# A change to a kernel

A Trainium2 kernel in raw Bass. Each change is traced through the code before it is run; then its result is given, and at the end why.

## The inputs

From the reference program:

~~~python
kernel_name = 'mk_macaron_d2_jaxref_r8_1c71b8'
~~~

The reference program's inputs, by name, type and shape:

~~~text
L0_attn_x: float32 [4, 512, 128]
L0_attn_wq: float32 [128, 128]
L0_attn_bq: float32 [128]
L0_attn_wk: float32 [128, 128]
L0_attn_bk: float32 [128]
L0_attn_wv: float32 [128, 128]
L0_attn_bv: float32 [128]
L0_attn_wo: float32 [128, 128]
L0_attn_bo: float32 [128]
L0_attn_rot_cos: float32 [512, 4]
L0_attn_rot_sin: float32 [512, 4]
L0_ffn_k0: bool [256, 512]
L0_ffn_k1: bool [512, 512]
L0_ffn_k2: bool [512, 128]
L0_ffn_s0: float32 []
L0_ffn_s1: float32 []
L0_ffn_s2: float32 []
L1_attn_W_write: float32 [128, 128]
L1_attn_W_read: float32 [128, 128]
L1_attn_W_beta: float32 [8, 128]
L1_attn_decay: float32 [8]
L1_ffn_Wqkv: float32 [6, 128, 3072]
L1_ffn_q_scale: float32 [6, 64]
L1_ffn_k_scale: float32 [6, 64]
L1_ffn_Wo: float32 [6, 1024, 128]
L1_ffn_ln_g: float32 [6, 128]
L1_ffn_ln_b: float32 [6, 128]
L1_ffn_W1: float32 [6, 128, 682]
L1_ffn_b1: float32 [6, 682]
L1_ffn_W2: float32 [6, 341, 128]
L1_ffn_b2: float32 [6, 128]
~~~

## The kernel

This version passes the check below. Parts that the changes do not touch are left out, as marked.

~~~python
from contextlib import ExitStack
import numpy as np
import concourse.bass as bass
from concourse import mybir
P = 128
F32 = mybir.dt.float32
BF16 = mybir.dt.bfloat16
U8 = mybir.dt.uint8
I32 = mybir.dt.int32
ALU = mybir.AluOpType
ACT = mybir.ActivationFunctionType
AXX = mybir.AxisListType.X
BATCH, SEQ, DIM = 4, 512, 128
TOKENS = BATCH * SEQ
TILES = SEQ // P
PER = BATCH * TILES
EPS = 1e-5
DEPTH, HEADS, DH, WIN = 6, 16, 64, 32
# ... lines 19 to 22 left out
KEYS = 2 * WIN
# ... lines 24 to 36 left out
NORMS = 2 * HEADS + TILES
# ... lines 38 to 45 left out
        self.col = EDGE + SPAN * self.g + self.t * P
# ... lines 47 to 50 left out
        self.col = EDGE + SPAN * self.g
class Step:
    def __init__(self, run, i, k):
        self.k, self.run, self.i = k, run, i
        self.T, self.A, self.B, self.C, self.D = [self.tile(age) for age in range(5)]
# ... lines 56 to 60 left out
    def rows(self, at):
# ... lines 62 to 92 left out
def spread(ap, axis, shape):
    return ap.unsqueeze(axis).broadcast_to(shape)
# ... lines 95 to 101 left out
def windowed_layers(nc, run, sem, Z, consts, dram):
# ... lines 103 to 107 left out
    with ctx:
        def sb(name, shape, dt=F32):
            return ctx.enter_context(nc.sbuf_tensor(f"{tag}_{name}", shape, dt))
# ... lines 111 to 152 left out
        act_sq, act_tq, act_tk, act_xt, act_pt = sem("act_sq"), sem("act_tq"), sem("act_tk"), sem("act_xt"), sem("act_pt")
# ... lines 154 to 200 left out
        def _(pe):
# ... lines 202 to 216 left out
            def scores(B):
# ... lines 218 to 221 left out
                for p in range(PAIRS):
                    for w in range(WINS):
                        col = B.t * P + w * WIN
                        for h in range(2):
                            rows = slice(DH * h, DH * h + DH)
# ... lines 227 to 236 left out
            def gather(C, half, bank):
                for v in range(2):
                    w = 2 * half + v
                    for h in range(2):
                        rows = slice(h * KEYS, (h + 1) * KEYS)
# ... lines 242 to 253 left out
            def merge(layer, parity, quarter):
# ... lines 255 to 258 left out
                rows = slice(DH * (quarter % 2), DH * (quarter % 2) + DH)
# ... lines 260 to 365 left out
            def step(s):
                T, A, B, C, D = s.T, s.A, s.B, s.C, s.D
# ... lines 368 to 424 left out
        def _(act):
# ... lines 426 to 447 left out
            def step(s):
                T, B, C, D = s.T, s.B, s.C, s.D
# ... lines 450 to 505 left out
        def _(dve):
# ... lines 507 to 535 left out
            def step(s):
                T, A, B, C, D = s.T, s.A, s.B, s.C, s.D
# ... lines 538 to 550 left out
                if s.down:
                    f = s.down
                    dve.wait_ge(pe_down, f.m + 1)
                    for half, at in ((lower, f.col), (upper, f.col + 1)):
                        rows = Z[half, at:at + SEQ]
# ... lines 556 to 558 left out
                if s.y:
                    f = s.y
                    dve.wait_ge(pe_y, D.n + 1)
                    for half, at in ((lower, f.col), (upper, f.col + 1)):
                        rows = Z[half, at:at + SEQ]
# ... lines 564 to 619 left out
        def _(pool):
# ... lines 621 to 631 left out
            def add(T, B, which, turned_out):
# ... lines 633 to 637 left out
            def invert_roots(chain, bc):
                pool.wait_ge(dve_guess, chain + 1)
                y = bits[:].bitcast(F32)
                for k in range(NEWTONS):
# ... lines 642 to 650 left out
                    if bc and k == NEWTONS - 1:
                        rows = slice(2 * HEADS, NORMS)
# ... lines 653 to 663 left out
            def step(s):
                T, A, B, C = s.T, s.A, s.B, s.C
# ... lines 666 to 686 left out
def rotary_tables():
# ... lines 688 to 693 left out
    both = lambda a, b: np.concatenate([a, b], -1)
    cos, sin = np.cos(freqs), np.sin(freqs)
    rows = []
    for s in (8.0 * scale, 1.0 / scale):
        rows.append([both(cos * s, cos * s), both(-sin * s, sin * s)])
    rows = np.array(rows).astype(np.float32)
    rows = rows.reshape(2, 2, TILES, P, DH).transpose(3, 0, 1, 2, 4)
# ... lines 701 to 721 left out
    out.update(w_1=w1, w_2=w2.reshape(depth, FFB, P, DIM).transpose(0, 2, 1, 3), vec=np.concatenate(cols, -1))
# ... lines 723 to 726 left out
GROUPS = DIM // D0
# ... lines 728 to 730 left out
KB = SEQ // P
# ... lines 732 to 741 left out
        ps = ctx.enter_context(nc.psum_tensor(f"{tag}_ps", [P, 5, SEQ], F32))
# ... lines 743 to 792 left out
        def sb(name, shape, dt=F32):
            return ctx.enter_context(nc.sbuf_tensor(f"{tag}_{name}", shape, dt))
# ... lines 795 to 798 left out
        ps = ctx.enter_context(nc.psum_tensor(f"{tag}_ps", [P, 8, SEQ], F32))
# ... lines 800 to 869 left out
    last = (J0 - 1) * QPAIRS
# ... lines 871 to 878 left out
def mixed_attention(nc, tag, XT, xn, consts, dram):
    ident, one = consts["ident"], consts["one"]
    with ExitStack() as ctx:
        def sb(name, shape, dt=F32):
            return ctx.enter_context(nc.sbuf_tensor(f"{tag}_{name}", shape, dt))
# ... lines 884 to 896 left out
        V = sb("V", [P, BATCH, H0, KB, D0 + 1])
# ... lines 898 to 904 left out
        ps = ctx.enter_context(nc.psum_tensor(f"{tag}_ps", [P, 8, SEQ], F32))
# ... lines 906 to 908 left out
        pe_ring, dve_ring, pe_st, act_e = [sem(n) for n in ("pe_ring", "dve_ring", "pe_st", "act_e")]
# ... lines 910 to 927 left out
        def _(pe):
# ... lines 929 to 931 left out
            for which in range(2):
                for g in range(GROUPS):
                    for r in range(QUADS):
                        col = which * GROUPS + g
# ... lines 936 to 949 left out
            for bh in range(BATCH * H0):
                for q in range(QUADS):
                    last = nc.tensor.matmul(
                        ps[32 * q:32 * q + 32, 0:V_BANKS, :].rearrange("p a (h d) -> p (a h) d", d=KB * D0)[:, bh, :],
                        xn[:, bh * TOK:(bh + 1) * TOK], w_v[:, :, q, :], start=True, stop=True,
                        skip_group_check=True)
# ... lines 956 to 1042 left out
        def _(dve):
# ... lines 1044 to 1071 left out
            for s in range(MIX_STEPS):
# ... lines 1073 to 1088 left out
                if at == 0 and 0 <= u < UNITS:
                    dve.wait_ge(pe_ring, n + 1)
# ... lines 1091 to 1095 left out
                    if u >= J0 and u % J0 == 0:
                        dve.wait_ge(pe_ring, ring_rows(u // J0 - 1) + 1)
# ... lines 1098 to 1101 left out
                if at == 0 and 0 <= u < UNITS and u % J0 == J0 - 1:
                    dve.wait_ge(pe_ring, n + 1)
# ... lines 1104 to 1106 left out
                if at == 0 and 0 <= u < UNITS and u % J0 == J0 - 1:
                    dve.wait_ge(pe_ring, n + 1)
                    cols = XT[:, u // J0 * SEQ:(u // J0 + 1) * SEQ].rearrange("p (t g) -> p g t", g=GROUPS)
                    nc.vector.scalar_tensor_tensor(cols, ps[:, n % RING, :].rearrange("p (g t) -> p g t", t=TOK),
                                                   b_o[:, 0:1], cols, ALU.add, ALU.add).then_inc(dve_ring, 1)
# ... lines 1112 to 1116 left out
def mixed_weights(i):
    A = lambda n: np.asarray(i[f"L0_attn_{n}"])
    rows = lambda v: np.broadcast_to(v.reshape(1, -1), (P, v.size))
# ... lines 1120 to 1132 left out
CH, HD = 64, 8
DD = DIM // HD
HQ, HALVES = 4, 2
SUB = 32
NT = TOKENS // P
# ... lines 1138 to 1147 stand in the diff
        assert name == "XT"
        return len(USES) * b - 1
    at = USES.index(name)
# ... lines 1151 to 1158 stand in the diff
    c64, c32 = np.arange(CH), np.arange(SUB)
    d = c64[None, :] - pos[:, None]
    d32 = c32[None, :] - i32[:, None]
    head = p // SUB
    low = lambda i, j: (i == j + 1) & (i % 2 == 1)
    def level(s):
        i, j = c64[None, :], pos[:, None]
# ... lines 1166 to 1173 stand in the diff
def delta_weights(i):
    A = lambda n: np.asarray(i[f"L1_attn_{n}"])
    f = lambda parts: np.ascontiguousarray(np.concatenate([np.asarray(x, np.float32) for x in parts], 1))
    decay = A("decay")
    head = np.arange(P) // SUB
    by_hr = decay.reshape(2, HQ).T.reshape(1, -1)
    w_read = np.zeros((2, HQ, SUB, DIM), np.float32)
# ... lines 1181 to 1187 left out
def delta_memory(nc, tag, XT, xn, consts, weights):
    ident = consts["ident"]
    d_w, d_tab, fetched = weights
    with ExitStack() as ctx:
        def sb(name, shape, dt=F32):
            return ctx.enter_context(nc.sbuf_tensor(f"{tag}_{name}", shape, dt))
        def sem(name):
            return ctx.enter_context(nc.semaphore(f"{tag}_{name}"))
        tab, at = {}, 0
# ... lines 1197 to 1205 left out
        decT = E[:, HD * CH:HD * CH + 2 * CH].rearrange("p (q i) -> p q i", q=2)
        at = HD * CH + 2 * CH
        dec = E[:, at:at + 2 * HD].rearrange("p (k h) -> p k h", k=2)
# ... lines 1209 to 1215 stand in the diff
        wkbT = sb("wkbT", [P, 2, BATCH, SEQ])
        R = sb("R", [P, NT, HD, SUB])
        rk_pad = R
        wk_dw = sb("wk_dw", [P, NT, HD, SUB])
        N_T = sb("N_T", [P, 2, HQ, 2, TILES, CH])
        attnT = sb("attnT", [P, 2, HQ, 2, TILES, CH])
        M_T = sb("M_T", [P, 2, HQ, 2, TILES, CH])
        sq = M_T[:].rearrange("p k h q t j -> p (k h q t j)")[:, 0:TOKENS]
        T = sb("T", [P, HQ, 2, TILES, SUB])
        TT = sb("TT", [P, 2, HQ, 2, TILES, SUB])
        V = sb("V", [P, 2, 2, 2, TILES, SUB])
# ... lines 1227 to 1229 left out
        U = sb("U", [P, TILES, HD * DD + DD])
        S = sb("S", [P, 2, 2, HQ, SUB])
        kv = sb("kv", [P, 2, HQ * DD])
        oT = sb("oT", [P, 2, SEQ])
        ps = ctx.enter_context(nc.psum_tensor(f"{tag}_ps", [P, 8, 512], F32))
        mk = lambda names: [sem(n) for n in names.split()]
        cleared, pe_x, act_sq, dve_sum, act_root, dve_norm, dve_rk = mk("cleared pe_x act_sq dve_sum act_root dve_norm dve_rk")
        pe_beta, act_beta, pe_bt, act_bt, act_rate, dve_arg, dve_tab = mk("pe_beta act_beta pe_bt act_bt act_rate dve_arg dve_tab")
        pe_rk, act_rk, pe_wk, dve_wk, pe_v, dve_r, pool_wkb = mk("pe_rk act_rk pe_wk dve_wk pe_v dve_r pool_wkb")
        pe_g, dve_n, dve_t0, dve_at, pool_m, pool_t, pool_rd, pool_xn = mk("pe_g dve_n dve_t0 dve_at pool_m pool_t pool_rd pool_xn")
        pe_ring, dve_v, act_t, dve_tt = mk("pe_ring dve_v act_t dve_tt")
        act_x1, dve_x1, dve_y2, act_x2, dve_x2, act_xt = mk("act_x1 dve_x1 dve_y2 act_x2 dve_x2 act_xt")
        pe_s1, act_u, act_oi, pe_s2, dve_kv, dve_s, dve_o, pe_y, dve_y = mk("pe_s1 act_u act_oi pe_s2 dve_kv dve_s dve_o pe_y dve_y")
        block = ctx.enter_context(nc.Block())
        def bank(b, name, r):
            return ps[:, 2 * (ring_use(b, name) % 2) + r, :]
        def pair(b, name):
            k = 2 * (ring_use(b, name) % 2)
            return ps[:, k:k + 2, :].rearrange("p r c -> p (r c)")
        @block.tensor
        def _(pe):
# ... lines 1251 to 1293 left out
            def keys(b, q, hr, at, n):
                return rkT[group(hr), q, b, at:at + n]
            def keys_beta(b, q, hr, at, n):
                return wkbT[group(hr), q, b, at:at + n]
            def gram_turned(b, t, q):
                for hr in range(HQ):
                    for c in range(2):
                        at = t * P + c * CH
                        last = nc.tensor.matmul(ps[CH * c:CH * c + CH, 4 + hr, (q * TILES + t) * CH:(q * TILES + t + 1) * CH],
                                                keys(b, q, hr, at, CH), keys_beta(b, q, hr, at, CH),
                                                start=True, stop=True, skip_group_check=True)
                return last
            def gram_blocks(b, t, q):
# ... lines 1307 to 1320 stand in the diff
                for hr in range(HQ):
                    for c in range(2):
                        at = t * P + c * CH
                        last = nc.tensor.matmul(ps[CH * c:CH * c + CH, 4 + hr, (q * TILES + t) * CH:(q * TILES + t + 1) * CH],
                                                keys(b, q, hr, at, CH), rkT[group(hr), q, b, 1 + at:1 + at + CH],
                                                start=True, stop=True, skip_group_check=True)
# ... lines 1327 to 1332 left out
                        last = nc.tensor.matmul(bank(b, "X1", t // 2)[g, (t % 2 * HD + h) * SUB:(t % 2 * HD + h + 1) * SUB],
                                                TT[g, b % 2, hr, q, t, :], R[g, b * TILES + t, h, :],
                                                start=True, stop=True, skip_group_check=True)
# ... lines 1336 to 1341 left out
                        last = nc.tensor.matmul(bank(b, "Y2", t // 2)[dst, (t % 2 * HD + h) * SUB:(t % 2 * HD + h + 1) * SUB],
                                                N_T[src, b % 2, hr, q, t, SUB:2 * SUB], X[src, t, h, :],
                                                start=True, stop=True, skip_group_check=True)
# ... lines 1345 to 1350 left out
                        last = nc.tensor.matmul(bank(b, "X2", t // 2)[g, (t % 2 * HD + h) * SUB:(t % 2 * HD + h + 1) * SUB],
                                                TT[g, b % 2, hr, q, t, :], Y[g, t, h, :],
                                                start=True, stop=True, skip_group_check=True)
                return last
            def solve_and_gram(b, nxt):
                if nxt is not None:
                    pe.wait_ge(pool_wkb, nxt + 1)
                    pe.wait_ge(dve_r, nxt + 1)
                    if nxt == 1:
                        pe.wait_ge(dve_r, BATCH)
                    elif nxt > 1:
                        pe.wait_ge(dve_y, nxt - 1)
                        pe.wait_ge(dve_o, CHUNKS * (nxt - 1))
                    for t in range(TILES):
                        for q in range(2):
# ... lines 1366 to 1372 stand in the diff
                            last = first_half(b, t, q)
                    last.then_inc(pe_ring, 1)
                if nxt is not None:
                    pe.wait_ge(dve_n, nxt + 1)
                    for t in range(TILES):
                        for q in range(2):
                            last = gram_blocks(nxt, t, q)
                    last.then_inc(pe_g, 1)
                if b is not None:
                    pe.wait_ge(act_x1, b + 1)
                    pe.wait_ge(dve_x1, b + 1)
                    for t in range(TILES):
                        for q in range(2):
# ... lines 1386 to 1392 stand in the diff
                    last.then_inc(pe_g, 1)
                if b is not None:
                    pe.wait_ge(dve_y2, 2 * b + 2)
# ... lines 1396 to 1398 left out
                    last.then_inc(pe_ring, 1)
            def turn_solution(b):
# ... lines 1401 to 1405 left out
                        last = nc.tensor.transpose(bank(b + 1, "XT", q)[:, t * P:(t + 1) * P],
                                                   X[:, t, q * HQ:(q + 1) * HQ, :].rearrange("p h d -> p (h d)"), ident[:])
                last.then_inc(pe_ring, 1)
            def state_step(b, n):
                t, rows = n // 2, slice(CH * (n % 2), CH * (n % 2) + CH)
                pe.wait_ge(dve_s, CHUNKS * b + n + 1)
                if n == 0:
                    pe.wait_ge(act_xt, b + 1)
# ... lines 1414 to 1416 left out
                if b or n:
                    pe.wait_ge(dve_o, CHUNKS * b + n)
                for q in range(2):
# ... lines 1420 to 1436 stand in the diff
                        last = nc.tensor.matmul(ps[group(hr), 7, q * CH:(q + 1) * CH], U[rows, t, h * DD:h * DD + SUB],
                                                attnT[rows, b % 2, hr, q, t, :], start=True, stop=True, skip_group_check=True)
                last.then_inc(pe_s2, 1)
            def output(b):
                pe.wait_ge(dve_o, CHUNKS * (b + 1))
# ... lines 1442 to 1448 stand in the diff
                        if part == 0:
                            turn_reads(other + 1)
                        elif part == 2:
                            turn_writes(other + 1)
# ... lines 1453 to 1524 stand in the diff
            solve_and_gram(None, 0)
            for b in range(BATCH):
                levels(b)
                solve_and_gram(b, b + 1 if b + 1 < BATCH else None)
            turn_solution(BATCH - 1)
            for n in range(CHUNKS):
# ... lines 1531 to 1534 left out
        def _(act):
# ... lines 1536 to 1541 left out
            nc.scalar.activation(rates[:], tab["rates"], ACT.Sigmoid).then_inc(act_rate, 1)
            act.wait_ge(pe_beta, 1)
            nc.scalar.activation(beta[:].rearrange("p t h -> p (t h)"), ps[:, 4, 0:NT * HD], ACT.Sigmoid).then_inc(act_beta, 1)
            for k in range(2 * BATCH):
                act.wait_ge(pe_bt, k + 1)
                nc.scalar.activation(wkbT[:, k % 2, k // 2, :], ps[:, 5 + k % 3, :], ACT.Sigmoid).then_inc(act_bt, 1)
            def take_reads(b):
                act.wait_ge(pe_rk, b + 1)
                nc.scalar.activation(rkT[:, :, b, 1:SEQ + 1], ps[:, 4:6, :], ACT.Copy).then_inc(act_rk, 1)
# ... lines 1551 to 1555 left out
            def take_values(b, n):
                rows = slice(CH * (n % 2), CH * (n % 2) + CH)
                act.wait_ge(pe_s1, CHUNKS * b + n + 1)
                act.wait_ge(cleared, 4)
                nc.scalar.activation(U[rows, n // 2, 0:HD * DD], ps[rows, 4, 0:HD * DD], ACT.Copy).then_inc(act_u, 1)
                if n == 0 and b:
# ... lines 1562 to 1599 stand in the diff
                g = group(0)
                nc.scalar.activation(X[g].rearrange("p t h j -> p (t h j)"), pair(b, "X1")[g], ACT.Copy).then_inc(act_x1, 1)
                act.wait_ge(pe_ring, ring_use(b, "X2") + 1)
                g = group(1)
                nc.scalar.activation(X[g].rearrange("p t h j -> p (t h j)"), pair(b, "X2")[g], ACT.Copy).then_inc(act_x2, 1)
            take_turned(BATCH - 1)
            for n in range(CHUNKS):
                take_values(BATCH - 1, n)
        @block.vector
        def _(dve):
# ... lines 1610 to 1619 left out
            for b in range(BATCH):
                nc.vector.tensor_tensor(rk_pad[:, b * TILES:(b + 1) * TILES].rearrange("p t h d -> p (t h) d")[:, :, 0:DD],
                                        ps[:, b, :].rearrange("p (g d) -> p g d", d=DD),
                                        spread(rinv[:, b * 32:(b + 1) * 32], 2, [P, 32, DD]), ALU.mult).then_inc(dve_rk, 1)
            dve.wait_ge(act_rate, 2)
            hr_rate, h_rate, p_rate = rates[:, 0:HD], rates[:, HD:2 * HD], rates[:, 2 * HD:]
            nc.vector.tensor_tensor(decays, spread(tab["dist"], 1, [P, HD, CH]), spread(hr_rate, 2, [P, HD, CH]),
                                    ALU.mult).then_inc(dve_arg, 1)
            nc.vector.tensor_tensor(decT, spread(tab["pos_row"], 1, [P, 2, CH]), spread(p_rate, 2, [P, 2, CH]),
                                    ALU.mult).then_inc(dve_arg, 1)
            nc.vector.tensor_tensor(dec, spread(tab["pos"], 2, [P, 2, HD]), spread(h_rate, 1, [P, 2, HD]),
                                    ALU.mult).then_inc(dve_arg, 1)
# ... lines 1632 to 1635 left out
            nc.vector.scalar_tensor_tensor(nbdec[:], beta[:], -1.0, spread(dec[:, 0, :], 1, [P, NT, HD]),
                                           ALU.mult, ALU.mult).then_inc(dve_tab, 1)
            nc.vector.tensor_tensor(LT[:], decays, spread(tab["neg_strict"], 1, [P, HD, CH]), ALU.mult).then_inc(dve_tab, 1)
# ... lines 1639 to 1650 stand in the diff
                wk = ps[:, 6:8, :].rearrange("p a (t h d) -> p (a t) h d", h=HD, d=SUB)
                nc.vector.tensor_tensor(wk_dw[:, tiles].rearrange("p t h d -> p t (h d)"),
                                        ps[:, 6:8, :].rearrange("p a (t x) -> p (a t) x", t=2),
                                        spread(decW[:], 1, [P, TILES, HD * SUB]), ALU.mult).then_inc(dve_wk, 1)
                nc.vector.tensor_tensor(R[:, tiles].rearrange("p t h d -> p (t h) d")[:, :, 0:DD],
                                        ps[:, 6:8, :].rearrange("p a (g d) -> p (a g) d", d=SUB)[:, :, 0:DD],
                                        spread(nbdec[:, tiles].rearrange("p t h -> p (t h)"), 2, [P, TILES * HD, DD]),
                                        ALU.mult).then_inc(dve_wk, 1)
            def take_v(b):
                tiles = slice(b * TILES, (b + 1) * TILES)
                dve.wait_ge(pe_v, b + 1)
                nc.vector.tensor_tensor(R[:, tiles].rearrange("p t h d -> p (t h) d")[:, :, DD:2 * DD],
                                        ps[:, 4, :].rearrange("p (g d) -> p g d", d=DD),
                                        spread(beta[:, tiles].rearrange("p t h -> p (t h)"), 2, [P, TILES * HD, DD]),
                                        ALU.mult).then_inc(dve_r, 1)
            def take_gram_turned(b):
                dve.wait_ge(pe_g, 3 * b + 1)
                nc.vector.tensor_tensor(N_T[:, b % 2].rearrange("p h q t j -> p (h q) t j"),
                                        ps[:, 4:8, :].rearrange("p h (q t j) -> p (h q) t j", q=2, t=TILES),
# ... lines 1670 to 1680 stand in the diff
                                        ps[:, 4:8, :].rearrange("p h (q t j) -> p (h q) t j", q=2, t=TILES),
                                        spread(LW[:], 2, [P, HD, TILES, CH]), ALU.mult).then_inc(dve_at, 1)
            def first_state(b):
                nc.vector.tensor_copy(S[:, 0, :, :, 0:DD],
                                      spread(tab["one_block"].rearrange("p (h d) -> p h d", d=DD), 1, [P, 2, HQ, DD])).then_inc(dve_s, 1)
            def next_state(b, n):
                dve.wait_ge(pe_s2, CHUNKS * b + n + 1)
                if n < CHUNKS - 1:
                    nc.vector.tensor_tensor(kv[:], ps[:, 5, 0:2 * 64].rearrange("p (q x) -> p q x", q=2),
                                            spread(tab["blocks"], 1, [P, 2, HQ * DD]), ALU.mult).then_inc(dve_kv, 1)
                    dve.wait_ge(dve_kv, (CHUNKS - 1) * b + n + 1)
                    dve.wait_ge(dve_s, CHUNKS * b + n + 1)
                    for q in range(2):
                        last = nc.vector.scalar_tensor_tensor(S[:, (n + 1) % 2, q, :, 0:DD], S[:, n % 2, q, :, 0:DD],
                                                              total[:, q:q + 1], kv[:, q].rearrange("p (h d) -> p h d", d=DD),
                                                              ALU.mult, ALU.add)
                    last.then_inc(dve_s, 1)
                dve.wait_ge(act_oi, CHUNKS * b + n + 1)
                nc.vector.tensor_tensor(oT[:, :, n * CH:(n + 1) * CH], oT[:, :, n * CH:(n + 1) * CH],
                                        ps[:, 7, 0:2 * CH].rearrange("p (q t) -> p q t", q=2), ALU.add).then_inc(dve_o, 1)
            def add_output(b):
                dve.wait_ge(pe_y, b + 1)
# ... lines 1703 to 1709 stand in the diff
                        if part == 2:
                            take_writes(other + 1)
# ... lines 1712 to 1753 stand in the diff
            take_gram_blocks(0)
            take_gram_reads(0)
            for b in range(BATCH):
# ... lines 1757 to 1760 left out
                dve.wait_ge(pe_ring, ring_use(b, "X1") + 1)
                g = group(2)
                nc.vector.tensor_copy(X[g].rearrange("p t h j -> p (t h j)"), pair(b, "X1")[g]).then_inc(dve_x1, 1)
                if more:
                    take_gram_blocks(b + 1)
                dve.wait_ge(pe_ring, ring_use(b, "Y2") + 1)
                for c in range(2):
                    g = group(2 * c + 1)
                    nc.vector.tensor_tensor(Y[g].rearrange("p t h j -> p (t h j)"), pair(b, "Y2")[g],
                                            R[g, b * TILES:(b + 1) * TILES].rearrange("p t h j -> p (t h j)"),
                                            ALU.add).then_inc(dve_y2, 1)
                if more:
                    take_gram_reads(b + 1)
                dve.wait_ge(pe_ring, ring_use(b, "X2") + 1)
                g = group(3)
                nc.vector.tensor_copy(X[g].rearrange("p t h j -> p (t h j)"), pair(b, "X2")[g]).then_inc(dve_x2, 1)
# ... lines 1777 to 1782 left out
        def _(pool):
            nc.gpsimd.memset(rk_pad[:], 0.0).then_inc(cleared, 1)
            nc.gpsimd.memset(rkT[:, :, :, 0:1], 0.0).then_inc(cleared, 1)
            nc.gpsimd.memset(U[:], 0.0).then_inc(cleared, 1)
            nc.gpsimd.memset(S[:], 0.0).then_inc(cleared, 1)
            pool.wait_ge(cleared, 4)
            def scale_writes(b):
                pool.wait_ge(act_rk, b + 1)
                pool.wait_ge(act_bt, 2 * b + 2)
                nc.gpsimd.tensor_tensor(wkbT[:, :, b, :], wkbT[:, :, b, :], rkT[:, :, b, 0:SEQ], ALU.mult).then_inc(pool_wkb, 1)
            def mask_level(b, l):
                if l == 0:
                    pool.wait_ge(dve_n, b + 1)
                if l >= 2:
                    pool.wait_ge(pe_ring, ring_use(b, f"W{l - 2}") + 1)
                elif b:
                    pool.wait_ge(pe_ring, ring_use(b - 1, f"W{l + 2}") + 1)
                nc.gpsimd.tensor_tensor(M_T[:, l % 2].rearrange("p h q t j -> p (h q t) j"),
                                        N_T[:, b % 2].rearrange("p h q t j -> p (h q t) j"),
                                        spread(tab["levT"][:, l * CH:(l + 1) * CH], 1, [P, HQ * 2 * TILES, CH]),
                                        ALU.mult).then_inc(pool_m, 1)
            def unit_diagonal(b):
                eye = spread(tab["ident32"], 1, [P, HQ * 2 * TILES, SUB])
                for k, M in enumerate((T[:], TT[:, b % 2])):
                    pool.wait_ge(dve_t0, 4 * b + 2 * k + 2)
                    M = M.rearrange("p h q t j -> p (h q t) j")
                    nc.gpsimd.tensor_tensor(M, M, eye, ALU.add).then_inc(pool_t, 1)
            def decay_reads(b):
                pool.wait_ge(pe_g, 3 * b + 2)
                pool.wait_ge(act_rate, 3)
                for q in range(2):
                    last = nc.gpsimd.tensor_tensor(wkbT[:, q, b, :].rearrange("p (c i) -> p c i", i=CH),
                                                   rkT[:, q, b, 1:SEQ + 1].rearrange("p (c i) -> p c i", i=CH),
                                                   spread(decT[:, q, :], 1, [P, CHUNKS, CH]), ALU.mult)
                last.then_inc(pool_rd, 1)
            scale_writes(0)
            for b in range(BATCH):
# ... lines 1820 to 1828 left out
                if b == 0:
                    scale_writes(3)
                    for k in range(BATCH):
                        cols = slice(k * SEQ, (k + 1) * SEQ)
                        nc.gpsimd.tensor_tensor(XT[:, cols], XT[:, cols], xn[:, cols], ALU.add).then_inc(pool_xn, 1)
                decay_reads(b)
def half_sum(nc, run, added, XT, ZT, fetch=()):
    with nc.Block() as block:
# ... lines 1837 to 1841 left out
        def _(dve):
            for half, at in ((slice(0, 64), EDGE), (slice(64, P), EDGE + 1)):
                x = XT[half, :].rearrange("p (b t) -> p b t", b=BATCH)
                z = ZT[half, at:at + BATCH * SPAN].rearrange("p (b t) -> p b t", b=BATCH)[:, :, 0:SEQ]
                nc.vector.scalar_tensor_tensor(x, z, 0.5, x, ALU.mult, ALU.add).then_inc(added, 1)
            dve.wait_ge(added, 2 * run + 2)
def build(nc, dram, out):
    with ExitStack() as ctx:
        def sb(name, shape, dt=F32):
            return ctx.enter_context(nc.sbuf_tensor(name, shape, dt))
        XT, ZT = sb("XT", [P, TOKENS]), sb("ZT", [P, TOKENS + 2 * P])
# ... lines 1853 to 1885 left out
        layer_norm(nc, 3, norm_sems, XT, ZT, consts, shifted=True)
# ... lines 1887 to 1891 left out
        layer_norm(nc, 5, norm_sems, XT, ZT, consts, shifted=True)
# ... lines 1893 to 1904 left out
    for part in (sign_weights, mixed_weights, delta_weights, layer_weights):
# ... lines 1906 to 1913 left out
~~~

## The check

Each version is built for the chip and then run in the instruction-level simulator with its race detector on. The run must end, and the outputs must be finite and agree with the reference within bounds. A version can fail by a data race, a semaphore race, a deadlock, NaN or inf, wrong values, a read of memory that it has not written, or a refusal by the build. The simulator fills memory that was never written with NaN and refuses most reads of bytes that still belong to an earlier tile.

## Change 1, to the kernel above

~~~diff
--- before.py
+++ after.py
@@ -1138,10 +1138,11 @@
 CHUNKS = SEQ // CH
 LEVELS = (2, 4, 8, 16)
 NL = len(LEVELS)
-SHIFTS = (1, 2, 1, 2, 0)
-USES = ("W0", "XT", "T0", "TT0", "W1", "T1", "TT1", "W2", "T2", "TT2", "W3", "TT3", "X1", "Y2", "X2")
-SCAN_AT, OUT_AT = 3, 20
-TAB = dict(dist=64, neg_strict=64, incl=64, lev0=SUB, lev0T=SUB, levT=NL * CH, ident32=SUB, pos_row=CH, pos=2,
+USES = ("W0", "XT", "T0", "W1", "T1", "W2", "T2", "W3", "T3", "X1", "Y2", "X2")
+PLACES = [("T0", k) for k in (1, 2, 3)] + [
+    (f"{m}{l}", k) for l in (1, 2, 3) for m, ks in (("W", (1, 3)), ("T", range(4))) for k in ks]
+OUT_AT = 2 * CHUNKS + 1
+TAB = dict(dist=64, neg_strict=64, incl=64, lev0=SUB, levT=NL * CH, ident32=SUB, pos_row=CH, pos=2,
            blocks=HQ * DD, one_block=HQ * DD, keep=2, rates=2 * HD + 2)
 def ring_use(b, name):
     if b == BATCH:
@@ -1151,8 +1152,10 @@
     return at - (at > 1) if b == 0 else len(USES) * b - 1 + at
 def group(a):
     return slice(SUB * a, SUB * a + SUB)
-def shift(level, r, a):
-    return a ^ SHIFTS[level] if r else a
+def traded(r, a):
+    return a ^ 2 * r
+def place(product, quarter):
+    return PLACES.index((product, quarter)) if (product, quarter) in PLACES else None
 def delta_tables():
     p = np.arange(P)
     pos, i32 = p % CH, p % SUB
@@ -1166,8 +1169,7 @@
         return (i // SUB == j // SUB) & (i // (2 * s) == j // (2 * s)) & (i // s % 2 == 1) & (j // s % 2 == 0)
     cols16 = np.arange(HQ * DD)
     own = head[:, None] == cols16[None, :] // DD
-    return [np.maximum(d, 0), -1.0 * (d > 0), d >= 0, -1.0 * low(i32[:, None], c32[None, :]),
-            -1.0 * low(c32[None, :], i32[:, None])] + [level(s) for s in LEVELS] + [
+    return [np.maximum(d, 0), -1.0 * (d > 0), d >= 0, -1.0 * low(i32[:, None], c32[None, :])] + [level(s) for s in LEVELS] + [
             d32 == 0, np.broadcast_to(c64[None, :] + 1, (P, CH)), np.stack([pos + 1, CH - 1 - pos], 1),
             own, own & (i32[:, None] - DD == cols16[None, :] % DD),
             np.stack([i32 < DD, i32 >= DD], 1)]
@@ -1209,7 +1211,7 @@
         e_one, e_total = E[:, at + 2 * HD:at + 3 * HD], E[:, at + 3 * HD:at + 3 * HD + 2]
         total, decW = sb("total", [P, 2]), sb("decW", [P, HD * SUB])
         LT, LW = sb("LT", [P, HD, CH]), sb("LW", [P, HD, CH])
-        LA0, LT0 = sb("LA0", [P, HQ, 2, SUB]), sb("LT0", [P, HQ, 2, SUB])
+        LA0 = sb("LA0", [P, HQ, 2, SUB])
         beta, nbdec = sb("beta", [P, NT, HD]), sb("nbdec", [P, NT, HD])
         sums, rinv = sb("sums", [P, NT * HD]), sb("rinv", [P, NT * HD])
         rkT = sb("rkT", [P, 2, BATCH, SEQ + 1])
@@ -1307,14 +1309,8 @@
                 for hr in range(HQ):
                     for a in range(4):
                         at, col = t * P + a * SUB, (q * TILES + t) * SUB
-                        nc.tensor.matmul(ps[group(a), 4 + hr, col:col + SUB],
-                                         keys_beta(b, q, hr, at, SUB), keys(b, q, hr, at, SUB),
-                                         start=True, stop=True, skip_group_check=True)
-                for hr in range(HQ):
-                    for a in range(4):
-                        at, col = t * P + a * SUB, 256 + (q * TILES + t) * SUB
-                        last = nc.tensor.matmul(ps[group(shift(0, hr % 2, a)), 4 + hr, col:col + SUB],
-                                                keys(b, q, hr, at, SUB), keys_beta(b, q, hr, at, SUB),
+                        last = nc.tensor.matmul(ps[group(a), 4 + hr, col:col + SUB],
+                                                keys_beta(b, q, hr, at, SUB), keys(b, q, hr, at, SUB),
                                                 start=True, stop=True, skip_group_check=True)
                 return last
             def gram_reads(b, t, q):
@@ -1366,7 +1362,7 @@
                             last = gram_turned(nxt, t, q)
                     last.then_inc(pe_g, 1)
                 if b is not None:
-                    pe.wait_ge(dve_tt, NL * (b + 1))
+                    pe.wait_ge(dve_tt, (NL + 1) * (b + 1))
                     pe.wait_ge(dve_r, b + 1)
                     for t in range(TILES):
                         for q in range(2):
@@ -1386,7 +1382,7 @@
                             last = coupling(b, t, q)
                     last.then_inc(pe_ring, 1)
                 if nxt is not None:
-                    pe.wait_ge(dve_t0, 4 * nxt + 4)
+                    pe.wait_ge(dve_t0, 2 * nxt + 2)
                     for t in range(TILES):
                         for q in range(2):
                             last = gram_reads(nxt, t, q)
@@ -1420,17 +1416,20 @@
                     nc.tensor.matmul(ps[rows, 4, q * 64:(q + 1) * 64], XTs[:, q, n * CH:(n + 1) * CH], S[:, n % 2, q, :, 0:DD],
                                      start=True, stop=True, skip_group_check=True)
                 for q in range(2):
-                    last = nc.tensor.matmul(ps[:, 6, q * CH:(q + 1) * CH], S[:, n % 2, q].rearrange("p h d -> p (h d)"),
-                                            wkbT[:, q, b, n * CH:(n + 1) * CH], start=True, stop=True, skip_group_check=True)
+                    for hr in range(HQ):
+                        g = group(hr)
+                        last = nc.tensor.matmul(ps[g, 6, q * CH:(q + 1) * CH], S[g, n % 2, q, hr, :],
+                                                wkbT[g, q, b, n * CH:(n + 1) * CH], start=True, stop=True,
+                                                skip_group_check=True)
                 last.then_inc(pe_s1, 1)
             def value_step(b, n):
                 t, rows = n // 2, slice(CH * (n % 2), CH * (n % 2) + CH)
                 pe.wait_ge(act_u, CHUNKS * b + n + 1)
                 if n < CHUNKS - 1:
                     for q in range(2):
-                        nc.tensor.matmul(ps[:, 5, q * 64:(q + 1) * 64],
-                                         wk_dw[rows, b * TILES + t, q * HQ:(q + 1) * HQ, :].rearrange("p h d -> p (h d)"),
-                                         U[rows, t, q * 64:(q + 1) * 64], start=True, stop=True, skip_group_check=True)
+                        for hr in range(HQ):
+                            nc.tensor.matmul(ps[group(hr), 5, q * 64:(q + 1) * 64], wk_dw[rows, b * TILES + t, q * HQ + hr, :],
+                                             U[rows, t, q * 64:(q + 1) * 64], start=True, stop=True, skip_group_check=True)
                 for q in range(2):
                     for hr in range(HQ):
                         h = q * HQ + hr
@@ -1442,7 +1441,10 @@
                 for q in range(2):
                     last = nc.tensor.matmul(ps[:, 4, :], w_read[:, q, :], oT[:, q, :], start=q == 0, stop=q == 1)
                 last.then_inc(pe_y, 1)
-            def between(b, at):
+            def between(b, product, quarter):
+                at = place(product, quarter)
+                if at is None:
+                    return
                 if b == 0:
                     other, part = divmod(at, 5)
                     if other + 1 < BATCH:
@@ -1453,72 +1455,59 @@
                         elif part == 3:
                             values(other + 1)
                 else:
-                    n, part = divmod(at - SCAN_AT, 2)
-                    if 0 <= n < CHUNKS:
+                    n, part = divmod(at, 2)
+                    if n < CHUNKS:
                         if part == 0:
                             state_step(b - 1, n)
                         else:
                             value_step(b - 1, n)
                     if at == OUT_AT:
                         output(b - 1)
+            def couple_blocks(b, l, quarter):
+                g, q = divmod(quarter, 2)
+                for t in range(TILES):
+                    col = (quarter * TILES + t) * SUB
+                    for r in range(2):
+                        for c in range(2):
+                            rows, out = slice(CH * c, CH * c + CH), CH * (c ^ r)
+                            last = nc.tensor.matmul(bank(b, f"W{l}", r)[out:out + CH, col:col + SUB],
+                                                    M_T[rows, l % 2, 2 * g + r, q, t, :], T[rows, 2 * g + r, q, t, :],
+                                                    start=True, stop=True, skip_group_check=True)
+                return last
+            def next_inverses(b, l, quarter):
+                g, q = divmod(quarter, 2)
+                for t in range(TILES):
+                    col = (quarter * TILES + t) * SUB
+                    for r in range(2):
+                        for a in range(4):
+                            y = group(traded(r, a))
+                            last = nc.tensor.matmul(bank(b, f"T{l}", r)[group(a), col:col + SUB],
+                                                    TT[y, b % 2, 2 * g + r, q, t, :], V[y, r, g, q, t, :],
+                                                    start=True, stop=True, skip_group_check=True)
+                return last
             def levels(b):
-                at = 0
                 for l in range(NL):
                     if l == 0:
-                        pe.wait_ge(pool_t, 2 * b + 1)
+                        pe.wait_ge(pool_t, b + 1)
                     else:
                         pe.wait_ge(act_t, (NL - 1) * b + l)
+                    if l == 1 and b:
+                        pe.wait_ge(act_xt, b)
                     pe.wait_ge(pool_m, NL * b + l + 1)
-                    for g in range(2):
-                        for q in range(2):
-                            for t in range(TILES):
-                                for r in range(2):
-                                    for a in range(4):
-                                        hr, s, col = 2 * g + r, a % 2, ((g * 2 + q) * TILES + t) * SUB
-                                        last = nc.tensor.matmul(bank(b, f"W{l}", r)[group(shift(l, r, a)), col:col + SUB],
-                                                                M_T[group(a), l % 2, hr, q, t, s * SUB:(s + 1) * SUB],
-                                                                T[group(a), hr, q, t, :], start=True, stop=True,
-                                                                skip_group_check=True)
-                        if g == 1:
+                    for k in range(4):
+                        last = couple_blocks(b, l, k)
+                        if k == 3:
                             last.then_inc(pe_ring, 1)
                             if l == 0 and b:
                                 turn_solution(b - 1)
-                        between(b, at)
-                        at += 1
+                        between(b, f"W{l}", k)
                     pe.wait_ge(dve_v, NL * b + l + 1)
-                    if l == 0:
-                        pe.wait_ge(pool_t, 2 * b + 2)
-                        if b:
-                            pe.wait_ge(act_xt, b)
-                    else:
-                        pe.wait_ge(dve_tt, NL * b + l)
-                    if l < NL - 1:
-                        for g in range(2):
-                            for q in range(2):
-                                for t in range(TILES):
-                                    for r in range(2):
-                                        for a in range(4):
-                                            hr, y, col = 2 * g + r, group(shift(l, r, a)), ((g * 2 + q) * TILES + t) * SUB
-                                            last = nc.tensor.matmul(bank(b, f"T{l}", r)[group(a), col:col + SUB],
-                                                                    TT[y, b % 2, hr, q, t, :], V[y, r, g, q, t, :],
-                                                                    start=True, stop=True, skip_group_check=True)
-                            if g == 1:
-                                last.then_inc(pe_ring, 1)
-                            between(b, at)
-                            at += 1
-                    for g in range(2):
-                        for q in range(2):
-                            for t in range(TILES):
-                                for r in range(2):
-                                    for a in range(4):
-                                        hr, y, col = 2 * g + r, group(shift(l, r, a)), ((g * 2 + q) * TILES + t) * SUB
-                                        last = nc.tensor.matmul(bank(b, f"TT{l}", r)[group(shift(l + 1, r, a)), col:col + SUB],
-                                                                V[y, r, g, q, t, :], TT[y, b % 2, hr, q, t, :],
-                                                                start=True, stop=True, skip_group_check=True)
-                        if g == 1:
+                    pe.wait_ge(dve_tt, (NL + 1) * b + l + 1)
+                    for k in range(4):
+                        last = next_inverses(b, l, k)
+                        if k == 3:
                             last.then_inc(pe_ring, 1)
-                        between(b, at)
-                        at += 1
+                        between(b, f"T{l}", k)
             turn_reads(0)
             turn_writes(0)
             values(0)
@@ -1562,38 +1551,34 @@
                     act.wait_ge(pe_y, b)
                 nc.scalar.activation(oT[:, :, n * CH:(n + 1) * CH], ps[:, 6, 0:2 * CH].rearrange("p (q t) -> p q t", q=2),
                                      ACT.Copy).then_inc(act_oi, 1)
-            def between(b, at):
+            def between(b, product, quarter):
+                at = place(product, quarter)
+                if at is None:
+                    return
                 if b == 0:
                     other, part = divmod(at, 5)
                     if other + 1 < BATCH and part == 0:
                         take_reads(other + 1)
                 else:
-                    n, part = divmod(at - SCAN_AT, 2)
-                    if 0 <= n < CHUNKS and part == 0:
+                    n, part = divmod(at, 2)
+                    if n < CHUNKS and part == 0:
                         take_values(b - 1, n)
             def take_turned(b):
                 act.wait_ge(pe_ring, ring_use(b + 1, "XT") + 1)
                 nc.scalar.activation(XTs[:].rearrange("p q t -> p (q t)"), pair(b + 1, "XT"), ACT.Copy).then_inc(act_xt, 1)
             def levels(b):
-                at = 0
                 for l in range(NL):
-                    for g in range(2):
-                        if l == 0 and b and g == 1:
+                    for k in range(4):
+                        if l == 0 and b and k == 3:
                             take_turned(b - 1)
-                        between(b, at)
-                        at += 1
-                    if l < NL - 1:
-                        for g in range(2):
-                            if g == 1:
-                                act.wait_ge(pe_ring, ring_use(b, f"T{l}") + 1)
-                                nc.scalar.activation(T[:].rearrange("p (g r) q t j -> p r g (q t j)", r=2),
-                                                     pair(b, f"T{l}").rearrange("p (r g x) -> p r g x", r=2, g=2),
-                                                     ACT.Copy).then_inc(act_t, 1)
-                            between(b, at)
-                            at += 1
-                    for g in range(2):
-                        between(b, at)
-                        at += 1
+                        between(b, f"W{l}", k)
+                    for k in range(4):
+                        if k == 3 and l < NL - 1:
+                            act.wait_ge(pe_ring, ring_use(b, f"T{l}") + 1)
+                            nc.scalar.activation(T[:].rearrange("p (g r) q t j -> p r g (q t j)", r=2),
+                                                 pair(b, f"T{l}").rearrange("p (r g x) -> p r g x", r=2, g=2),
+                                                 ACT.Copy).then_inc(act_t, 1)
+                        between(b, f"T{l}", k)
             for b in range(BATCH):
                 levels(b)
                 act.wait_ge(pe_ring, ring_use(b, "X1") + 1)
@@ -1639,12 +1624,10 @@
             ones = spread(e_one, 2, [P, HD, SUB])
             nc.vector.tensor_tensor(LA0[:].rearrange("p h q j -> p (h q) j"), spread(tab["lev0"], 1, [P, HD, SUB]), ones,
                                     ALU.mult).then_inc(dve_tab, 1)
-            nc.vector.tensor_tensor(LT0[:].rearrange("p h q j -> p (h q) j"), spread(tab["lev0T"], 1, [P, HD, SUB]), ones,
-                                    ALU.mult).then_inc(dve_tab, 1)
             nc.vector.tensor_tensor(LW[:], decays, spread(tab["incl"], 1, [P, HD, CH]), ALU.mult).then_inc(dve_tab, 1)
             nc.vector.tensor_scalar(total[:], e_total, tab["keep"][:, 0:1], tab["keep"][:, 1:2], ALU.mult,
                                     ALU.add).then_inc(dve_tab, 1)
-            dve.wait_ge(dve_tab, 6)
+            dve.wait_ge(dve_tab, 5)
             def take_writes(b):
                 tiles = slice(b * TILES, (b + 1) * TILES)
                 dve.wait_ge(pe_wk, b + 1)
@@ -1670,11 +1653,9 @@
                                         spread(LT[:], 2, [P, HD, TILES, CH]), ALU.mult).then_inc(dve_n, 1)
             def take_gram_blocks(b):
                 dve.wait_ge(pe_g, 3 * b + 2)
-                for at, out, L in ((0, T[:], LA0), (256, TT[:, b % 2], LT0)):
-                    for q in range(2):
-                        nc.vector.tensor_tensor(out[:, :, q], ps[:, 4:8, at + q * P:at + (q + 1) * P]
-                                                .rearrange("p h (t j) -> p h t j", t=TILES),
-                                                spread(L[:, :, q, :], 2, [P, HQ, TILES, SUB]), ALU.mult).then_inc(dve_t0, 1)
+                for q in range(2):
+                    nc.vector.tensor_tensor(T[:, :, q], ps[:, 4:8, q * P:(q + 1) * P].rearrange("p h (t j) -> p h t j", t=TILES),
+                                            spread(LA0[:, :, q, :], 2, [P, HQ, TILES, SUB]), ALU.mult).then_inc(dve_t0, 1)
             def take_gram_reads(b):
                 dve.wait_ge(pe_g, 3 * b + 3)
                 nc.vector.tensor_tensor(attnT[:, b % 2].rearrange("p h q t j -> p (h q) t j"),
@@ -1703,7 +1684,10 @@
                 dve.wait_ge(pool_xn, b + 1)
                 cols = slice(b * SEQ, (b + 1) * SEQ)
                 nc.vector.tensor_tensor(XT[:, cols], XT[:, cols], ps[:, 4, :], ALU.add).then_inc(dve_y, 1)
-            def between(b, at):
+            def between(b, product, quarter):
+                at = place(product, quarter)
+                if at is None:
+                    return
                 if b == 0:
                     other, part = divmod(at, 5)
                     if other + 1 < BATCH:
@@ -1712,42 +1696,46 @@
                         elif part == 3:
                             take_v(other + 1)
                 else:
-                    n, part = divmod(at - SCAN_AT, 2)
-                    if 0 <= n < CHUNKS and part == 1:
+                    n, part = divmod(at, 2)
+                    if n < CHUNKS and part == 1:
                         next_state(b - 1, n)
                     if at == OUT_AT:
                         add_output(b - 1)
+            def turn_inverses(b, source):
+                out = TT[:, b % 2].rearrange("p (g r) q t j -> p r g (q t j)", r=2)
+                nc.vector.transpose(out[:, 0], source(0))
+                low, high = slice(0, CH), slice(CH, P)
+                nc.vector.transpose(out[high, 1], source(1)[low])
+                nc.vector.transpose(out[low, 1], source(1)[high]).then_inc(dve_tt, 1)
             def levels(b):
-                at = 0
                 if b == 1:
                     dve.wait_ge(cleared, 4)
                 if b:
                     first_state(b - 1)
+                dve.wait_ge(pool_t, b + 1)
+                turn_inverses(b, lambda r: T[:].rearrange("p (g r) q t j -> p r g (q t j)", r=2)[:, r])
                 for l in range(NL):
-                    for g in range(2):
-                        if g == 1:
+                    for k in range(4):
+                        if k == 3:
                             dve.wait_ge(pe_ring, ring_use(b, f"W{l}") + 1)
                             nc.vector.tensor_tensor(V[:].rearrange("p r g q t j -> p (r g q t) j"),
                                                     pair(b, f"W{l}").rearrange("p (m j) -> p m j", j=SUB),
                                                     spread(tab["ident32"], 1, [P, 2 * 2 * 2 * TILES, SUB]),
                                                     ALU.add).then_inc(dve_v, 1)
-                        between(b, at)
-                        at += 1
-                    if l < NL - 1:
-                        for g in range(2):
-                            between(b, at)
-                            at += 1
-                    for g in range(2):
-                        if g == 1:
-                            dve.wait_ge(pe_ring, ring_use(b, f"TT{l}") + 1)
-                            nc.vector.tensor_copy(TT[:, b % 2].rearrange("p (g r) q t j -> p r g (q t j)", r=2),
-                                                  pair(b, f"TT{l}").rearrange("p (r g x) -> p r g x", r=2, g=2)
-                                                  ).then_inc(dve_tt, 1)
-                        between(b, at)
-                        at += 1
+                        between(b, f"W{l}", k)
+                    for k in range(4):
+                        if k == 3:
+                            dve.wait_ge(pe_ring, ring_use(b, f"T{l}") + 1)
+                            if l < NL - 1:
+                                turn_inverses(b, lambda r: bank(b, f"T{l}", r).rearrange("p (g x) -> p g x", g=2))
+                            else:
+                                nc.vector.transpose(TT[:, b % 2].rearrange("p (g r) q t j -> p r g (q t j)", r=2),
+                                                    pair(b, f"T{l}").rearrange("p (r g x) -> p r g x", r=2, g=2)
+                                                    ).then_inc(dve_tt, 1)
+                        between(b, f"T{l}", k)
             nc.vector.tensor_copy(decW[:].rearrange("p (h d) -> p h d", d=SUB), spread(dec[:, 1, :], 2, [P, HD, SUB])
                                   ).then_inc(dve_tab, 1)
-            dve.wait_ge(dve_tab, 7)
+            dve.wait_ge(dve_tab, 6)
             take_writes(0)
             take_v(0)
             take_gram_turned(0)
~~~

### Trace

1. Hunks in order.
 - `USES` drops from 15 to 12 names (the `TT` uses go, `T3` is added). `PLACES`, `place` and `traded` replace the running `at` and `SHIFTS`. `OUT_AT` changes. `lev0T` leaves `TAB` and `delta_tables`.
 - SBUF `LT0` is removed.
 - `gram_blocks` (PE) writes only columns 0 to 255 of banks 4 to 7.
 - `solve_and_gram` changes its waits on `dve_tt` and `dve_t0`.
 - `state_step` and `value_step` are split per `hr` into banks 6 and 5.
 - PE `levels` becomes `couple_blocks` and `next_inverses`, with new waits on `pool_t`, `act_xt` and `dve_tt`.
 - ACT `between` and `levels` are renumbered.
 - DVE loses one `dve_tab` increment and two `dve_t0` increments per batch. `turn_inverses` fills `TT` by `nc.vector.transpose`.

2. Tables. `lev0T` goes from both `TAB` and the list from `delta_tables`, at the same position after `lev0`, so the offsets still agree. The `dve_tab` increments before the first wait are `nbdec`, `LT`, `LA0`, `LW` and `total`: five, matching `dve.wait_ge(dve_tab, 5)`. `decW` makes six, matching the next wait.

3. Places. `PLACES` has 3 + 3 × (2 + 4) = 21 entries, indices 0 to 20. At b = 0, other batches 1 to 3 need indices 0 to 14. For b > 0, `CHUNKS` = 8 needs indices 0 to 15, and `OUT_AT` = 17 is reached. All three engines use one `place`, so their order agrees.

4. Ring for b = 0. `W0` is use 0, `T0` 1, `W1` 2, `T1` 3, up to `T3` 7, `X1` 8, `Y2` 9, `X2` 10. For b = 1, `W0` is 11 and `XT` 12. PE increments `pe_ring` once per W and once per T, eight in `levels(0)`, which agrees. Pair 0 (banks 0, 1) is rewritten by `W1` after PE passed `dve_v` >= 1, so `W0` was read by then. Pair 1 is rewritten by `T1` after `act_t` >= 1 and `dve_tt` >= 2.

5. Is the new wide product right? `couple_blocks` takes `M_T[rows, ..., :]`, 64 by 64, against 64 rows of `T`. The level mask has `i // SUB == j // SUB`, so cross blocks are zero and each 32-row output uses only its own block. For r = 1 the output lands at `CH * (c ^ 1)`, group a ^ 2. `traded(1, a)` is a ^ 2, and `turn_inverses` swaps the halves of `TT` for r = 1. The VectorE page gives that transpose as independent 32 by 32 blocks, which is what is wanted. The index placement closes. Writes from the two row tiles fall in different quadrants of a bank.

6. `state_step` reads `S[g, ..., hr, :]`, 32 by 32, against `wkbT[g, ...]`, writing quadrant `hr` of bank 6. `S` is cleared in full and its blocks are own-head only, so the off-diagonal terms dropped were zero. `value_step` splits its output rows into four quadrants with the same contraction. Neither accumulates across instructions, so the bit clearing by `start=True` harms nothing.

7. `dve_tt` count: one initial turn plus one for each of four levels, five per batch. PE waits for 5b + l + 1 in `levels` and 5(b + 1) before the solve. These agree.

8. `dve_t0` count: `take_gram_blocks` now has only `for q in range(2)` with `.then_inc(dve_t0, 1)`, so two per batch. PE's gram reads wait for `2 * nxt + 2`, which agrees. Who else waits on `dve_t0`? The Pool function `unit_diagonal`, which no hunk touches:
 `for k, M in enumerate((T[:], TT[:, b % 2])):`
 `pool.wait_ge(dve_t0, 4 * b + 2 * k + 2)`
 then an add with `.then_inc(pool_t, 1)`. At b = 0, k = 0 it wants 2: met by `take_gram_blocks(0)`, and `pool_t` becomes 1. At k = 1 it wants 4, while only 2 increments have been made.

9. Can the third and fourth increments arrive while Pool stands there? They come from `take_gram_blocks(1)`, which the DVE loop over b reaches only after its b = 0 `X1` wait and copy. `X1` is issued in PE's `solve_and_gram(0, 1)`, after `levels(0)`. The block also waits for `pe_g` >= 5, from that same PE call.

10. Does PE's `levels(0)` need Pool past k = 1? PE waits `pool_m` >= l + 1 for each level, so level 2 needs three masks. The Pool call order is in lines left out, but it is bounded by printed waits: `mask_level(0, 2)` waits for `pe_ring` to show `W0`, and PE issues `W0` only after `pool_t` >= 1, incremented only in `unit_diagonal`. Pool is one instruction stream, so `unit_diagonal(0)` must stand before `mask_level(0, 2)` for the original to run at all. The call finishes only after k = 1.

11. The cycle is closed. Pool waits for `dve_t0` >= 4. DVE reaches that after `X1`. PE reaches `X1` after level 2. Level 2 needs `pool_m` >= 3, which Pool cannot give. PE can finish at most level 1. No schedule breaks this.

12. Could something earlier be reported? After `T0`, ACT copies `pair(b, "T0")` into `T` while DVE transposes the same two banks into `TT`. Both wait only for the same `pe_ring` value, over all quadrants. The PSUM page states that a ScalarE read and a VectorE read of one bank and quadrant collide on the chip. No printed line orders the two. Whether the check's detector counts two reads is not shown, and their overlap depends on timing. This is a possible B at level 0, while step 11 holds on every schedule.

13. Legality of `nc.vector.transpose` with three-dimensional fp32 operands and a half-partition move: the VectorE page lists a DVE transpose in 32 by 32 blocks, and every start is 0 or 64. The shapes match, [128, 2, 256] or [64, 2, 256] on both sides. Nothing printed refuses it.

14. Weighing. The certain fault is the unchanged Pool loop, still counting four `dve_t0` increments per batch and still adding a diagonal to `TT`, which the new code forms from the finished `T`. With two increments per batch it blocks at b = 0, k = 1 and the engines stop in a cycle. The shared read of `T0` is the next most likely report. The forecast is a hang.

Verdict before the run: it deadlocks (chance of passing: 3 in 100).

### Result

The version failed with a data race.

~~~text
PsumBankConflict: PSUM bank conflict (core 0): Activation READ(a1_ps) and the earlier DVE READ(a1_ps) both use PSUM bank 2, partitions 0-31, and nothing orders them: the earlier instruction is DVE instruction #2017 and engine Activation is only synchronized with DVE instructions through #2016.
Prior Instruction I-28849 : DVE StreamTranspose wait:S[a1_pe_ring]>=2 out=[dt.float32@a1_TT_set:[[2048, 128], [512, 2], [1, 256]]] in=[dt.float32@a1_ps_set+1024:[[4096, 128], [1, 512]]] 
Current Instruction I-28612 : ACT Activation wait:S[a1_pe_ring]>=2 out=[dt.float32@a1_T_set:[[1024, 128], [256, 2], [512, 2], [1, 256]]] in=[dt.float32@a1_ps_set+1024:[[4096, 128], [1, 1024]], 0, 1, 0] func=ActivationFunctionType.Copy  update:S[a1_act_t]++1
~~~

## Trying a fix

Step 12 found it: DVE's first `T0` transpose, #2017, and ACT's copy both wait only for `pe_ring` >= 2 and read bank 2. Steps 8 to 11 found the hidden hang in `unit_diagonal`. A repair must queue ACT behind `dve_tt` and drop Pool's `TT` pass.

~~~diff
--- before.py
+++ after.py
@@ -1576,4 +1576,5 @@
                         if k == 3 and l < NL - 1:
                             act.wait_ge(pe_ring, ring_use(b, f"T{l}") + 1)
+                            act.wait_ge(dve_tt, (NL + 1) * b + l + 2)
                             nc.scalar.activation(T[:].rearrange("p (g r) q t j -> p r g (q t j)", r=2),
                                                  pair(b, f"T{l}").rearrange("p (r g x) -> p r g x", r=2, g=2),
@@ -1792,8 +1793,7 @@
             def unit_diagonal(b):
                 eye = spread(tab["ident32"], 1, [P, HQ * 2 * TILES, SUB])
-                for k, M in enumerate((T[:], TT[:, b % 2])):
-                    pool.wait_ge(dve_t0, 4 * b + 2 * k + 2)
-                    M = M.rearrange("p h q t j -> p (h q t) j")
-                    nc.gpsimd.tensor_tensor(M, M, eye, ALU.add).then_inc(pool_t, 1)
+                pool.wait_ge(dve_t0, 2 * b + 2)
+                M = T[:].rearrange("p h q t j -> p (h q t) j")
+                nc.gpsimd.tensor_tensor(M, M, eye, ALU.add).then_inc(pool_t, 1)
             def decay_reads(b):
                 pool.wait_ge(pe_g, 3 * b + 2)
~~~

The initial turn and level l make 5b + l + 2 increments of `dve_tt`, so ACT copies only after all three transposes have read the banks. DVE's turn needs no ACT work placed later, so the wait adds no cycle. `pool_t` now rises once per batch, as PE and DVE count it. The left-out waits, and later batches that the run never reached, could still hide a fault; a pass is more likely. Chance of passing: 76 in 100.

The patched version passed the check.

The pass bears out the race: of the two hunks, only the added wait orders the two readers. That wait was not run without the Pool hunk, so the hang that the Pool hunk removes rests on the count and on the order that step 10 infers for left-out lines. The patched version was not run on a chip. The added wait cures the shared read by putting ACT's copy behind DVE's transposes at levels 0 to 2. "A repair must queue ACT behind `dve_tt`" is too strong: DVE waiting for `act_t` orders the readers too.

## Why change 1 failed

The PSUM page of the Trainium skill decides the case: two engines may not use one bank and quadrant at once, reads against reads included. A run on a chip would go wrong wherever the reads overlap in time: the page measures error 1004 and mostly wrong data.

Before the change `T` and `TT` had neighbouring ring uses, hence different bank pairs. `T3` has only the DVE reader.

The second rule is arithmetic: a wait's target must follow the number of increments left.

The trace in hindsight. Step 12 found the real fault: "No printed line orders the two." It then let the report depend on timing, while the message names a missing order, which holds on every schedule.

Step 14 ranked the hang first without asking which is met first. Step 11 itself allows PE to finish up to level 1 before Pool's block stops it, and the `T0` readers come at level 0, so the conflict can precede the hang. Whether it does depends on `mask_level(0, 0)` standing before `unit_diagonal(0)` in the left-out Pool lines; the run, which reached the `T0` readers, shows that it does.

To carry over. When a change lets a second engine access a PSUM bank that another engine also accesses, check that a wait or a chain of waits orders the two in every quadrant that they share, reads against reads included. When a version holds both such a conflict and a later hang, place each in the loop before ranking them.
